# A change to a kernel

A Trainium2 kernel in raw Bass. Each change is traced through the code before it is run; then its result is given, and at the end why.

## The inputs

The reference program's inputs, by name, type and shape:

~~~text
x: float32 [2, 128, 256]
ctx_1024: float32 [2, 2048, 128]
mask_BxS2_bf1: bool [2, 2048]
L0_xattn_Wq: float32 [256, 2048]
L0_xattn_Wk: float32 [128, 1024]
L0_xattn_Wv: float32 [128, 1024]
L0_xattn_Wo: float32 [2048, 256]
L0_attn_w_q: float32 [256, 2048]
L0_attn_w_kv: float32 [256, 1024]
L0_attn_w_dense: float32 [2048, 256]
L0_ffn_gate_w: float32 [256, 16]
L0_ffn_expert_bias: float32 [16]
L0_ffn_shared_gate_w: float32 [256, 128]
L0_ffn_shared_up_w: float32 [256, 128]
L0_ffn_shared_down_w: float32 [128, 256]
L0_ffn_experts_gate_up: float32 [16, 256, 256]
L0_ffn_experts_down: float32 [16, 128, 256]
~~~

## The kernel

This version passes the check below. Parts that the changes do not touch are left out, as marked.

~~~python
from contextlib import ExitStack
import concourse.bass as bass
from concourse import mybir
ALU = mybir.AluOpType
ACT = mybir.ActivationFunctionType
AX = mybir.AxisListType
F32 = mybir.dt.float32
F32R = mybir.dt.float32r
U8 = mybir.dt.uint8
BF16 = mybir.dt.bfloat16
P = 128
NEG = -1e38
FAR = 3e38
EPS = 1e-5
def after(eng, sem, value):
    if not isinstance(value, int) or value > 0:
        eng.wait_ge(sem, value)
def later(g):
    return not isinstance(g, int) or g > 0
def perceiver_layer(nc, x, ctx_tokens, key_mask, xq_w, xk_w, xv_w, xo_w, sq_w, skv_w, sd_w,
                    gate_w, expert_bias, sh_gate_w, sh_up_w, sh_down_w, ex_gu_w, ex_down_w, out):
    B, T, H = x.shape
    _, KEYS, VIS = ctx_tokens.shape
    assert B == 2 and T == P and VIS == P and H == 2 * P
    HB = H // P
    XH = xq_w.shape[1] // P
    G = xk_w.shape[1] // P
    J = XH // G
    NBLK = KEYS // P
    CH = 512
    NCH = KEYS // CH
    SCALE = float(P) ** -0.5
    SH = sq_w.shape[1] // P
    R = skv_w.shape[1] // (2 * P)
    HR = SH // R
    E = gate_w.shape[1]
    F = ex_down_w.shape[1]
    RING = 4
    assert J == 2 and NCH == 4 and HR == 4 and F == P and E % RING == 0
    QD = 4
# ... lines 41 to 45 left out
    LAST = B * G - 1
# ... lines 47 to 54 left out
    sd_v = sd_w.rearrange("(r h p) n -> r p h n", p=P, r=R)
# ... lines 56 to 59 left out
    with ExitStack() as stack:
        def sb(name, shape, dt=F32):
            return stack.enter_context(nc.sbuf_tensor(name, shape, dt))
        def sem(name):
            return stack.enter_context(nc.semaphore(name))
# ... lines 65 to 69 left out
        ident = sb("ident", [P, P])
# ... lines 71 to 113 left out
        wq2 = blocks0[:, 0:1024]
        wkv2 = blocks0[:, 1024:1536]
        wd2 = blocks0[:, 1536:2560]
        parts_hi = ctxT_hi[:].rearrange("p b k -> p (b k)")
        parts_lo = ctxT_lo[:].rearrange("p b k -> p (b k)")
        wq2_hi, wq2_lo = parts_hi[:, 0:1024], parts_lo[:, 0:1024]
        wk2_hi, wk2_lo = (v[:, 1024:1280].rearrange("p (k e) -> p k e", k=HB) for v in (parts_hi, parts_lo))
        wk2 = wkv2.rearrange("p (k s e) -> p k s e", k=HB, s=2)[:, :, 0, :]
        wv2_raw = wkv2.rearrange("p (k s e) -> p k s e", k=HB, s=2)[:, :, 1, :]
        wv2 = blocks0[:, 2560:2816].rearrange("p (k e) -> p k e", k=HB)
        wd2_hi, wd2_lo = parts_hi[:, 1536:2560], parts_lo[:, 1536:2560]
        c2_hi = parts_hi[:, 2560:3584].rearrange("p (b n) -> p b n", b=B)
        c2_lo = parts_lo[:, 2560:3584].rearrange("p (b n) -> p b n", b=B)
        gu_hi, gu_lo = (
            v[:].rearrange("p b i d -> p (b i d)")[:, 0:RING * HB * 2 * F].rearrange("p (s n) -> p s n", s=RING)
            for v in (ctx_hi, ctx_lo))
        dn_hi, dn_lo = (v[:].rearrange("p b i d -> p (b i d)")[:, RING * HB * 2 * F:][:, 0:RING * H]
# ... lines 131 to 137 left out
        p2 = work[:, 1536:2560].rearrange("p (b h k) -> p b h k", b=B, h=HR)
# ... lines 139 to 142 left out
        ring_gu = ctx_raw[:, 0:2048].rearrange("p (s k f) -> p s k f", s=RING, k=HB)
        ring_dn = ctx_raw[:, 2048:3072].rearrange("p (s n) -> p s n", s=RING)
        sg = ctx_raw[:, 3072:3584].rearrange("p (s t) -> p s t", s=2)
        hT = ctx_raw[:, 3584:4096].rearrange("p (s t) -> p s t", s=2)
        last_psum, last2_psum = sem("last_psum"), sem("last2_psum")
        pair = [stack.enter_context(nc.psum_tensor(f"pair{i}", [P, PAIR], F32)) for i in range(2)]
        rest_banks = [stack.enter_context(nc.psum_tensor(f"bank{i}", [P, CH], F32)) for i in range(4, 8)]
        bank = [pair[i // 2][:, i % 2 * CH:(i % 2 + 1) * CH] for i in range(4)] + [v[:] for v in rest_banks]
        X_BANK = bank[0:2]
        O_BANK = [bank[4][:, p * J * T:(p + 1) * J * T] for p in range(B)]
        O_FINAL = bank[3][:, 0:J * T]
        YO_BANK, WQK_BANK, Q_BANK = bank[5], bank[6], bank[7]
        D_LAST = (bank[7], bank[1])
        CTX_BANK = [bank[i] for i in (2, 3, 4, 5, 4, 5, 4, 5)]
        TURN_BANK = [bank[i] for i in (7, 6, 0, 1, 7, 6, 0, 1)]
# ... lines 158 to 167 left out
        GU, DWN, D_END = bank[0:2], (bank[3], bank[4], bank[5], bank[7]), (bank[2], bank[6])
# ... lines 169 to 174 left out
        ln_stat, ln_pow, xn_ready = sem("ln_stat"), sem("ln_pow"), sem("xn_ready")
# ... lines 176 to 185 left out
        scores, masked, exps, turned = sem("scores"), sem("masked"), sem("exps"), sem("turned")
        landed = [sem(f"landed{b}") for b in range(B)]
        pT_hi_ready, pT_lo_ready = sem("pT_hi_ready"), sem("pT_lo_ready")
        final_psum, final_hi_ready, final_lo_ready = sem("final_psum"), sem("final_hi_ready"), sem("final_lo_ready")
        av, final_av = sem("av"), sem("final_av")
        rden_step, some_key_ready = sem("rden_step"), sem("some_key_ready")
        oT_hi_ready, oT_ready, y_psum, yT_hi_ready, yT_ready, out_psum, added = (
            sem("oT_hi_ready"), sem("oT_ready"), sem("y_psum"), sem("yT_hi_ready"), sem("yT_ready"),
            sem("out_psum"), sem("added"))
        ld_wq2, ld_wkv2, ld_wd2 = sem("ld_wq2"), sem("ld_wkv2"), sem("ld_wd2")
        wq2_hi_ready, wk2_hi_ready, wd2_hi_ready = sem("wq2_hi_ready"), sem("wk2_hi_ready"), sem("wd2_hi_ready")
        wq2_ready, wk2_ready, wd2_ready = sem("wq2_ready"), sem("wk2_ready"), sem("wd2_ready")
        wv2_ready = sem("wv2_ready")
        qa_psum, qb_psum, kv2_psum = sem("qa_psum"), sem("qb_psum"), sem("kv2_psum")
        first_q, first_kv, first_qk_ready, first_qb_ready = (
            sem("first_q"), sem("first_kv"), sem("first_qk_ready"), sem("first_qb_ready"))
        qa_ready, qb_ready, k2_ready, v2_ready = sem("qa_ready"), sem("qb_ready"), sem("k2_ready"), sem("v2_ready")
        s2_psum, s2_masked, s2_negmax, s2_exps, s2_rden, s2_probs = (
            sem("s2_psum"), sem("s2_masked"), sem("s2_negmax"), sem("s2_exps"), sem("s2_rden"), sem("s2_probs"))
        p2T_psum, p2T_ready, c2_psum, c2_hi_ready, c2_ready, d2_psum, added2 = (
            sem("p2T_psum"), sem("p2T_ready"), sem("c2_psum"), sem("c2_hi_ready"), sem("c2_ready"),
            sem("d2_psum"), sem("added2"))
        ld_gate = sem("ld_gate")
        ld_gu = [sem(f"ld_gu{i}") for i in range(RING)]
        ld_dn = [sem(f"ld_dn{i}") for i in range(RING)]
        gu_hi_ready, gu_ready = sem("gu_hi_ready"), sem("gu_ready")
        dn_hi_ready, dn_ready, h_hi_ready, h_lo_ready = (
            sem("dn_hi_ready"), sem("dn_ready"), sem("h_hi_ready"), sem("h_lo_ready"))
# ... lines 214 to 222 left out
        def _(sp):
            sp.dma_start(resid[:], x_v).then_inc(ld_x, 16)
            def load_wq(g):
                after(sp, wq_ready, g)
                sp.dma_start(wq[:], xq_v[g]).then_inc(ld_wq, 16)
            def load_wk(g):
                after(sp, wkT_psum, g)
                sp.dma_start(wk[:], xk_v[g]).then_inc(ld_wk, 16)
            def load_o(g):
                after(sp, wo_ready, g)
                sp.dma_start(wv[:], xv_v[g]).then_inc(ld_wv, 16)
                sp.dma_start(wo[:], xo_v[g]).then_inc(ld_wo, 16)
            def load_mask(p):
                b = 1 - p
                sp.dma_start(mask8[:, p, :], key_mask[b:b + 1, :].broadcast_to([P, KEYS])).then_inc(ld_mask[p], 16)
# ... lines 238 to 248 left out
            sp.dma_start(gatew[:], gate_w.rearrange("(k p) e -> p k e", p=P)).then_inc(ld_gate, 16)
# ... lines 250 to 253 left out
            def move_blocks(g, p):
                after(sp, av, 4 * (2 * g + p - 1))
                sp.wait_ge(turned, 2 * (2 * g + p) + 2)
                for r in range(QD):
                    for q in range(QD):
                        move(sp, p, q, (q + r) % QD)
# ... lines 260 to 263 left out
            with sp.Fori(1, G - 3) as g:
# ... lines 265 to 278 left out
            sp.wait_ge(landed[0], 256 * G)
            def load_qkv(r):
                after(sp, wq2_ready, r)
                sp.dma_start(wq2.rearrange("p (k e) -> p k e", k=HB), sq_v[r]).then_inc(ld_wq2, 16)
                after(sp, wv2_ready, r)
                after(sp, wk2_ready, r)
                for i in range(2):
# ... lines 286 to 293 stand in the diff
            sp.dma_start(ring_gu[:, 0, :, 0:F], sh_gate_w.rearrange("(k p) f -> p k f", p=P)).then_inc(ld_gu[0], 16)
            sp.dma_start(ring_gu[:, 0, :, F:2 * F], sh_up_w.rearrange("(k p) f -> p k f", p=P)).then_inc(ld_gu[0], 16)
            sp.dma_start(ring_dn[:, 0, :], sh_down_w).then_inc(ld_dn[0], 16)
            for m in range(1, RING):
                sp.dma_start(ring_gu[:, m], exgu_v[m - 1]).then_inc(ld_gu[m], 16)
                sp.dma_start(ring_dn[:, m, :], ex_down_w[m - 1]).then_inc(ld_dn[m], 16)
            load_qkv(1)
            with sp.Fori(1, R - 1) as r:
                load_qkv(r + 1)
                load_d(r)
            load_d(R - 1)
            def load_expert(i, s):
                m = RING * i + s
                sp.wait_ge(gu_ready, m - RING + 1)
                sp.dma_start(ring_gu[:, s], exgu_v[m - 1]).then_inc(ld_gu[s], 16)
                sp.wait_ge(dn_ready, m - RING + 1)
                sp.dma_start(ring_dn[:, s, :], ex_down_w[m - 1]).then_inc(ld_dn[s], 16)
            with sp.Fori(1, E // RING) as i:
# ... lines 312 to 314 left out
            for b in range(B):
                sp.wait_ge(added3, B * E + b + 1)
                sp.dma_start(out_v[:, b, :], resid[:, b, :]).then_inc(stored, 16)
            sp.wait_ge(stored, 16 * B)
        @block.gpsimd
        def _(pool):
            pool.memset(ident[:], 0.0).then_inc(consts, 1)
# ... lines 322 to 332 left out
            def power(b, n):
                pool.wait_ge(ln_stat, 3 * (B * n + b + 1))
                pool.tensor_tensor(rstd[:, b], var_eps[:, b], minus_half[:], ALU.pow).then_inc(ln_pow, 1)
            def rest(dst, src, hi, ready):
                pool.tensor_tensor(dst, src, hi.bitcast(F32), ALU.subtract).then_inc(ready, 1)
# ... lines 338 to 369 left out
            power(0, 0)
            power(1, 0)
# ... lines 372 to 379 left out
            with pool.Fori(2, G - 2) as g:
# ... lines 381 to 383 left out
            rest_o(G - 1)
            for c in range(4):
                rest_p(LAST - 1, 0, c)
            def split_q(r):
                pool.wait_ge(wq2_hi_ready, r + 1)
                rest(wq2_lo, wq2, wq2_hi, wq2_ready)
            def split_k(r):
                pool.wait_ge(wk2_hi_ready, r + 1)
# ... lines 392 to 428 stand in the diff
                pool.wait_ge(dn_hi_ready, RING)
                two = slice(first, first + 2)
                pool.tensor_tensor(dn_lo[:, two], ring_dn[:, two], dn_hi[:, two].bitcast(F32),
# ... lines 432 to 437 stand in the diff
            split_expert(E // RING, 0)
        @block.tensor
        def _(pe):
            def product(dst, w, x, start, stop):
                pe.matmul(dst, w[1], x[0], start=start, stop=False)
                pe.matmul(dst, w[0], x[1], start=False, stop=False)
                return pe.matmul(dst, w[0], x[0], start=False, stop=stop)
            def ctx_chunk(c):
# ... lines 446 to 449 left out
                for i in range(4):
                    blk = p * NBLK + 4 * k + i
                    last = pe.transpose(CTX_BANK[c][:, i * P:(i + 1) * P], ctx_raw[:, blk * P:(blk + 1) * P], ident[:])
                last.then_inc(ctxT_psum, 1)
            def xn_transpose(b, n, dst):
                pe.wait_ge(xn_ready, B * n + b + 1)
                for k in range(HB):
                    last = pe.transpose(dst[:, k * P:(k + 1) * P], xn[:, b, k * P:(k + 1) * P], ident[:])
                last.then_inc(xnT_psum, 1)
            def wk_transpose(g):
                pe.wait_ge(ld_wk, 16 * (g + 1))
                after(pe, qk_lo_ready, 2 * g)
                pe.transpose(WQK_BANK[:, 0:P], wk[:], ident[:]).then_inc(wkT_psum, 1)
            def q_project(g, j):
                if j == 0:
                    pe.wait_ge(wq_ready, g + 1)
                for k in range(HB):
                    cols = slice(j * P, (j + 1) * P)
                    last = product(Q_BANK.rearrange("p (b j t) -> p j b t", b=B, j=J)[:, j],
# ... lines 469 to 471 left out
                if j == J - 1:
                    last.then_inc(q_psum, 1)
            def q_fold(g):
                pe.wait_ge(wkT_ready, g + 1)
                pe.wait_ge(q_ready, g + 1)
                product(WQK_BANK[:], (wkT_hi[:], wkT_lo[:]), (qT_hi[:], qT_lo[:]), True, True).then_inc(qk_psum, 1)
            def score(g, m):
# ... lines 479 to 483 left out
                for i in range(2):
                    keys = slice((2 * h + i) * CH, (2 * h + i + 1) * CH)
                    dst = bank[2 * (m % 2) + i]
                    last = product(dst, (qk_hi[:, p, j], qk_lo[:, p, j]), (ctxT_hi[:, p, keys], ctxT_lo[:, p, keys]),
                                   True, True)
                last.then_inc(scores, 1)
            def attend(u, p, c):
                pe.wait_ge(pT_lo_ready, 4 * u + c + 1)
                dst = O_BANK[p].rearrange("p (j q t) -> p j q t", j=J, q=QD)
                for i in range(4):
                    blk = 4 * c + i
                    last = product(dst, (ctx_hi[:, p, blk], ctx_lo[:, p, blk]),
                                   (hi_block(c, i), lo_block(p, blk)), blk == 0, blk == NBLK - 1)
                last.then_inc(av, 1)
            def y_project(n, g):
                w = (wkT_hi, wkT_lo) if isinstance(g, int) and g == G - 1 else (wv_hi, wv_lo)
                pe.wait_ge(wv_ready, g + 1)
                pe.wait_ge(oT_ready, n + 1)
                after(pe, added, 2 * n)
                product(YO_BANK[:, 0:J * T], (w[0][:], w[1][:]), (oT_hi[:], oT_lo[:]),
                        True, True).then_inc(y_psum, 1)
            def out_project(n, g):
                w = (wq_hi, wq_lo) if isinstance(g, int) and g == G - 1 else (wo_hi, wo_lo)
                pe.wait_ge(wo_ready, g + 1)
                pe.wait_ge(yT_ready, n + 1)
                for j in range(J):
                    rows = slice(j * T, (j + 1) * T)
                    last = product(YO_BANK[:, j * H:(j + 1) * H], (yT_hi[:, rows], yT_lo[:, rows]),
                                   (w[0][:, j], w[1][:, j]), True, True)
                last.then_inc(out_psum, 1)
# ... lines 514 to 573 left out
            def turn_final(f):
# ... lines 575 to 580 left out
                for i in range(4):
                    cols = slice((4 * c + i) * P, (4 * c + i + 1) * P)
                    last = pe.transpose(TURN_BANK[f][:, i * P:(i + 1) * P], probs[:, j, cols], ident[:])
                last.then_inc(final_psum, 1)
            def attend_final(c):
                pe.wait_ge(final_lo_ready, 4 + c + 1)
                dst = O_FINAL.rearrange("p (j t) -> p j t", j=J)
                for i in range(4):
                    blk = 4 * c + i
                    last = product(dst, (ctx_hi[:, 1, blk], ctx_lo[:, 1, blk]),
                                   (ctxT_hi[:, :, blk * P:(blk + 1) * P], ctxT_lo[:, :, blk * P:(blk + 1) * P]),
                                   blk == 0, blk == NBLK - 1)
                last.then_inc(final_av, 1)
# ... lines 594 to 601 left out
            QA, QB, KV, D_BANK = bank[0], bank[1], bank[2], bank[7]
            SC, PC = bank[3:5], bank[5:7]
            XT = [(xnT_hi[:, k, :], xnT_lo[:, k, :]) for k in range(HB)]
            def keep_warm(where, count):
                for _ in range(count):
                    pe.matmul(where, pT_hi[:, 0, 0:P], pT_hi[:, 0, 0:CH], start=True, stop=True)
            def query(head, cols, done):
                dst, h = (QA, QB)[head // 2], head % 2
                for k in range(HB):
                    at = (k * HR + head) * P
                    last = product(dst[:, h * B * T + cols.start:h * B * T + cols.stop],
                                   (wq2_hi[:, at:at + P], wq2_lo[:, at:at + P]),
                                   [v[:, cols] for v in XT[k]], k == 0, k == HB - 1)
                if h == 1:
                    last.then_inc(done, 1)
            def queries2(r, cols):
                pe.wait_ge(wq2_ready, r + 1)
                for head in range(HR):
                    query(head, cols, (qa_psum, qb_psum)[head // 2])
            def keys_values2(r, cols, done):
                pe.wait_ge(wk2_ready, r + 1)
                pe.wait_ge(wv2_ready, r + 1)
                after(pe, v2_ready, r)
                for k in range(HB):
                    product(KV[:, cols], (wk2_hi[:, k], wk2_lo[:, k]), [v[:, cols] for v in XT[k]],
                            k == 0, k == HB - 1)
                if isinstance(r, int) and r == 0:
                    pe.wait_ge(xnT_whole, cols.stop // T)
                for b in range(cols.start // T, cols.stop // T):
                    for k in range(HB):
                        last = pe.matmul(KV[:, (B + b) * P:(B + b + 1) * P], xnT[:, k, b * T:(b + 1) * T],
                                         wv2[:, k], start=(k == 0), stop=(k == HB - 1))
                last.then_inc(done, 1)
            def scores2(r, b):
                for h in range(HR):
                    mm = pe.matmul(SC[b][:, h * P:(h + 1) * P], q2T[:, h, b * T:(b + 1) * T],
                                   k2T[:, b * T:(b + 1) * T], start=True, stop=True)
                mm.then_inc(s2_psum, 1)
            def attend2(r):
                pe.wait_ge(v2_ready, r + 1)
# ... lines 642 to 662 stand in the diff
                for b in range(0 if before else 1, B):
# ... lines 664 to 682 stand in the diff
            attend(LAST - 2, 1, 3)
            for c in range(2):
                attend_final(c)
            y_project(LAST - 2, G - 2)
            for c in range(2, 4):
                attend_final(c)
            out_project(LAST - 2, G - 2)
            attend(LAST - 1, 0, 0)
            y_project(LAST - 1, G - 1)
            attend(LAST - 1, 0, 1)
            out_project(LAST - 1, G - 1)
# ... lines 694 to 730 stand in the diff
                pe.wait_ge(gu_ready, m + 1)
                after(pe, h_ready, m - 1)
                for half in range(2):
                    for k in range(HB):
                        at = (2 * k + half) * F
                        mm = product(GU[s % 2][:, half * B * T:(half + 1) * B * T],
                                     (gu_hi[:, s, at:at + F], gu_lo[:, s, at:at + F]), XT[k], k == 0, k == HB - 1)
                mm.then_inc(gu_psum, 1)
            def down(i, s):
# ... lines 740 to 742 left out
                after(pe, added3, B * (m - (RING if isinstance(m, int) else 2) + 1))
                for b in range(B):
                    rows = slice(b * T, (b + 1) * T)
                    mm = product(DWN[s][:, b * H:(b + 1) * H], (hT_hi[:, s, rows], hT_lo[:, s, rows]),
                                 (dn_hi[:, s], dn_lo[:, s]), True, True)
                mm.then_inc(down_psum, 1)
            pe.wait_ge(ld_gate, 32)
            for b in range(B):
                pe.wait_ge(xnT_whole, B + b + 1)
                for k in range(HB):
                    mm = pe.matmul(bank[6][:, b * E:(b + 1) * E], xnT[:, k, b * T:(b + 1) * T], gatew[:, k, :],
                                   start=(k == 0), stop=(k == HB - 1))
            mm.then_inc(logits, 1)
# ... lines 756 to 770 left out
            pe.wait_ge(ld_dn[0], 16 * (E // RING + 1))
# ... lines 772 to 776 left out
        def _(act):
            act.preload_act_table(ACT.Exp)
            act.dma_start(ctx_raw[:, 0:CH], ctx_v[1, :, 0:CH]).then_inc(ld_ctx[0], 16)
            def ctx_chunk(c):
                b, k = divmod(c, NCH)
                act.wait_ge(ctxT_psum, c + 1)
                act.activation(ctxT_hi[:, b, k * CH:(k + 1) * CH], CTX_BANK[c][:], ACT.Copy).then_inc(ctxT_hi_ready, 1)
            def ctx_round(c):
                b, k = divmod(c, NCH)
                act.wait_ge(ld_ctx[c], 16)
                act.activation(ctx_hi[:, b, 4 * k:4 * k + 4].rearrange("p i d -> p (i d)"),
                               ctx_raw[:, c * CH:(c + 1) * CH], ACT.Copy).then_inc(ctx_hi_ready, 1)
            def xnT_copy(b, n, src):
                act.wait_ge(xnT_psum, B * n + b + 1)
                rows = src[:, 0:HB * P].rearrange("p (k t) -> p k t", k=HB)
                act.activation(xnT_hi[:, :, b * T:(b + 1) * T], rows, ACT.Copy).then_inc(xnT_hi_ready, 1)
                return rows
            def xnT_copy_whole(b, n, rows):
                act.wait_ge(xnT_ready, B * n + b + 1)
                act.activation(xnT[:, :, b * T:(b + 1) * T], rows, ACT.Copy).then_inc(xnT_whole, 1)
            def wkT_copy(g):
                act.wait_ge(wkT_psum, g + 1)
                act.activation(wkT_hi[:], WQK_BANK[:, 0:P], ACT.Copy).then_inc(wkT_hi_ready, 1)
            def q_copy(g):
                act.wait_ge(q_psum, g + 1)
                act.activation(qT_hi[:], Q_BANK[:], ACT.Copy).then_inc(q_hi_ready, 1)
            def fold_copy(g, p):
# ... lines 804 to 809 left out
                act.activation(qk_hi[:, p].rearrange("p j t -> p (j t)"), WQK_BANK[:, b * J * T:(b + 1) * J * T],
                               ACT.Copy).then_inc(qk_hi_ready, 1)
# ... lines 812 to 837 left out
            def oT_copy(n, src, p, done, count):
# ... lines 839 to 841 left out
                act.activation(oT_hi[:], src, ACT.Copy, scale=some_key[:, p]).then_inc(oT_hi_ready, 1)
            def yT_copy(n):
                act.wait_ge(y_psum, n + 1)
                act.activation(yT_hi[:], YO_BANK[:, 0:J * T], ACT.Copy).then_inc(yT_hi_ready, 1)
            def oT_unit(u, p):
                oT_copy(u, O_BANK[p], p, av, 4 * (u + 1))
# ... lines 848 to 876 left out
            def final_hi(f):
                act.wait_ge(final_psum, f + 1)
                act.activation(turned_block(f, 0), TURN_BANK[f], ACT.Copy).then_inc(final_hi_ready, 1)
# ... lines 880 to 907 left out
            with act.Fori(2, G - 2) as g:
                group(g, True, True, True)
            group(G - 2, False, True, True)
            group(G - 1, False, False, True, last=True)
# ... lines 912 to 916 left out
                final_hi(f)
            p_round(G - 1, 0, 0)
            oT_unit(LAST - 2, 1)
            p_round(G - 1, 0, 1)
            yT_copy(LAST - 2)
            p_round(G - 1, 0, 2)
            p_round(G - 1, 0, 3)
# ... lines 924 to 937 stand in the diff
                act.wait_ge(s2_negmax, 2 * r + b + 1)
                for h in range(HR):
                    act.activation(p2[:, b, h], p2[:, b, h], ACT.Exp, bias=nm2[:, b, h:h + 1],
                                   accum_out=ds2[:, b, h:h + 1]).then_inc(s2_exps, 1)
            def copy_c(r):
                for b in range(B):
                    act.wait_ge(c2_psum, 2 * r + b + 1)
                    act.activation(c2_hi[:, b], PC[b][:], ACT.Copy).then_inc(c2_hi_ready, 1)
            def group2(r, before, behind):
                if before:
                    exps2(r, 0)
                if before:
# ... lines 950 to 982 stand in the diff
                act.activation(sg[:, s % 2], GU[s % 2][:, 0:B * T], ACT.Silu).then_inc(silu_ready, 1)
            rows = [xnT_copy(b, 2, (bank[2], bank[5])[b]) for b in range(B)]
            for b in range(B):
                xnT_copy_whole(b, 2, rows[b])
            act.wait_ge(logits, 1)
            act.activation(sc.rearrange("p b e -> p (b e)"), bank[6][:, 0:B * E], ACT.Exp,
                           scale=-1.0).then_inc(gate_exp, 1)
            def round_gu(m, s, fill):
                act.wait_ge(gu_psum, m - RING + 1)
                act.wait_ge(ld_gu[s], fill)
                act.activation(gu_hi[:, s], ring_gu[:, s].rearrange("p k f -> p (k f)"),
                               ACT.Copy).then_inc(gu_hi_ready, 1)
            def round_dn(m, s, fill):
                act.wait_ge(down_psum, m - RING + 1)
                act.wait_ge(ld_dn[s], fill)
                act.activation(dn_hi[:, s], ring_dn[:, s], ACT.Copy).then_inc(dn_hi_ready, 1)
            def unit(i, s, gu_on, dn_on):
                m = RING * i + s
                silu(m, s)
                if gu_on:
                    t, turn = (s + 3) % RING, i + (s + 3) // RING
                    round_gu(m + 3, t, 16 * turn + (32 if t == 0 else 16))
                act.wait_ge(h_ready, m + 1)
                act.activation(hT_hi[:, s], hT[:, s % 2], ACT.Copy).then_inc(h_hi_ready, 1)
# ... lines 1007 to 1018 left out
        def _(dve):
# ... lines 1020 to 1026 left out
            def norm_apply(b, n):
                dve.wait_ge(ln_pow, B * n + b + 1)
                after(dve, xnT_psum, B * (n - 1) + b + 1)
                dve.tensor_scalar(xn[:, b, :], resid[:, b, :], meanvar[:, b, 0:1], rstd[:, b],
                                  ALU.subtract, ALU.mult).then_inc(xn_ready, 1)
            def xnT_rest(b, n, src):
                dve.wait_ge(xnT_hi_ready, B * n + b + 1)
                dve.tensor_tensor(xnT_lo[:, :, b * T:(b + 1) * T], src[:, 0:HB * P].rearrange("p (k t) -> p k t", k=HB),
                                  xnT_hi[:, :, b * T:(b + 1) * T].bitcast(F32), ALU.subtract).then_inc(xnT_ready, 1)
            def ctx_chunk(c):
                b, k = divmod(c, NCH)
                dve.wait_ge(ctxT_hi_ready, c + 1)
                cols = slice(k * CH, (k + 1) * CH)
# ... lines 1040 to 1047 left out
            def rest_of(lo, src, hi, hi_ready, count, ready):
                dve.wait_ge(hi_ready, count + 1)
                dve.tensor_tensor(lo[:], src[:, 0:lo.shape[1]], hi[:].bitcast(F32), ALU.subtract).then_inc(ready, 1)
# ... lines 1051 to 1087 left out
            def oT_rest(n, src, p):
                dve.wait_ge(oT_hi_ready, n + 1)
                dve.scalar_tensor_tensor(oT_lo[:], src, some_key[:, p], oT_hi[:].bitcast(F32),
                                         ALU.mult, ALU.subtract).then_inc(oT_ready, 1)
            def yT_rest(n):
                rest_of(yT_lo, YO_BANK, yT_hi, yT_hi_ready, n, yT_ready)
            def add_out(n, u, p):
# ... lines 1095 to 1097 left out
                for j in range(J):
                    if j:
                        dve.wait_ge(added, 2 * n + 1)
                    dve.scalar_tensor_tensor(resid[:, b, :], YO_BANK[:, j * H:(j + 1) * H], rden[:, p, j:j + 1],
                                             resid[:, b, :], ALU.mult, ALU.add).then_inc(added, 1)
            def group(g, fold_on, out_on, last=False):
# ... lines 1104 to 1108 left out
                if out_on:
                    oT_rest(2 * (g - 2) + 1, O_BANK[1], 1)
                mask_pair(g, 1)
                mask_pair(g, 2)
                if fold_on:
                    q_rest(g + 1)
                    wkT_rest(g + 1)
                if out_on:
                    yT_rest(2 * (g - 2) + 1)
                mask_pair(g, 3)
# ... lines 1119 to 1129 stand in the diff
                yT_rest(2 * (g - 1))
                mask_pair(g, 7)
                if not last:
                    turn(g, 2)
                    turn(g, 3)
            def final_lo(f):
                dve.wait_ge(final_hi_ready, f + 1)
                dve.tensor_tensor(turned_block(f, 1), TURN_BANK[f], turned_block(f, 0).bitcast(F32),
                                  ALU.subtract).then_inc(final_lo_ready, 1)
            QB, KV, D_BANK = bank[1], bank[2], bank[7]
            SC, PC = bank[3:5], bank[5:7]
            def first_qb(b, done, count, ready):
                cols = slice(b * T, (b + 1) * T)
                dve.wait_ge(done, count)
                dve.tensor_copy(q2T[:, 2:4, cols],
                                QB[:].rearrange("p (h t) -> p h t", h=2)[:, :, cols]).then_inc(ready, 1)
            def scale2(r, b):
                dve.wait_ge(s2_psum, 2 * r + b + 1)
                dve.scalar_tensor_tensor(p2[:, b], SC[b][:].rearrange("p (h k) -> p h k", h=HR), SCALE,
                                         causal[:].unsqueeze(1).broadcast_to([P, HR, P]),
                                         ALU.mult, ALU.add).then_inc(s2_masked, 1)
            def max2(r, b):
                dve.wait_ge(s2_masked, 2 * r + b + 1)
                dve.tensor_reduce(nm2[:, b], p2[:, b], AX.X, ALU.max, negate=True).then_inc(s2_negmax, 1)
            def round_to(hi, raw, ready):
                dve.tensor_copy(hi, raw).then_inc(ready, 1)
# ... lines 1156 to 1159 left out
            def round_kv(r):
                after(dve, kv2_psum, r)
                dve.wait_ge(ld_wkv2, 32 * (r + 1))
                round_to(wk2_hi, wk2, wk2_hi_ready)
                dve.tensor_copy(wv2, wv2_raw).then_inc(wv2_ready, 1)
            def round_d(r):
                after(dve, d2_psum, r)
                dve.wait_ge(ld_wd2, 16 * (r + 1))
                round_to(wd2_hi, wd2, wd2_hi_ready)
# ... lines 1169 to 1211 left out
            with dve.Fori(2, G - 1) as g:
                group(g, True, True)
            group(G - 1, False, True, last=True)
            for f in range(2):
                final_lo(f)
            add_out(LAST - 3, LAST - 3, 0)
            denominators(LAST - 1, 0)
            for f in range(2, 8):
                final_lo(f)
            oT_rest(LAST - 2, O_BANK[1], 1)
            yT_rest(LAST - 2)
            add_out(LAST - 2, LAST - 2, 1)
            denominators(LAST, 1)
            oT_rest(LAST - 1, O_FINAL, 1)
            yT_rest(LAST - 1)
            dve.wait_ge(added, 2 * (LAST - 1))
            add_out(LAST - 1, LAST, 1)
# ... lines 1229 to 1247 stand in the diff
                dve.wait_ge(qb_psum, r + 1)
                dve.tensor_copy(q2T[:, 2:4].rearrange("p h t -> p (h t)"), QB[:]).then_inc(qb_ready, 1)
            def copy_v(r):
                after(dve, c2_psum, 2 * r)
                dve.wait_ge(k2_ready, r + 1)
                dve.tensor_copy(v2.rearrange("p b d -> p (b d)"), KV[:, B * P:2 * B * P]).then_inc(v2_ready, 1)
            def rest_c(r):
                for b in range(B):
                    dve.wait_ge(c2_hi_ready, 2 * r + b + 1)
                    dve.tensor_tensor(c2_lo[:, b], PC[b][:], c2_hi[:, b].bitcast(F32),
                                      ALU.subtract).then_inc(c2_ready, 1)
            def add2(r):
                dve.wait_ge(d2_psum, r + 1)
                rows = resid[:].rearrange("p b n -> p (b n)")
                dve.tensor_tensor(rows, D_BANK[:], rows, ALU.add).then_inc(added2, 1)
            def group2(r, before, behind, split):
                for b in range(0 if before else 1, B):
                    scale2(r, b)
                    max2(r, b)
                copy_v(r)
                if before:
                    rest_c(r - 1)
                for b in range(B):
                    dve.wait_ge(s2_exps, HR * (2 * r + b + 1))
# ... lines 1272 to 1284 stand in the diff
            group2(0, False, True, True)
            with dve.Fori(1, R - 2) as r:
# ... lines 1287 to 1313 stand in the diff
                return v.broadcast_to([P, B, E])
            flow = [0]
            def chained(ins):
                flow[0] += 1
                ins.then_inc(route_step, 1)
                dve.wait_ge(route_step, flow[0])
            def gated(m, s):
# ... lines 1321 to 1356 left out
            def unit(i, s, dn_on):
# ... lines 1358 to 1366 left out
                if dn_on:
                    dve.wait_ge(dn_hi_ready, m + 2)
# ... lines 1369 to 1413 left out
~~~

## The check

Each version is built for the chip and then run in the instruction-level simulator with its race detector on. The run must end, and the outputs must be finite and agree with the reference within bounds. A version can fail by a data race, a semaphore race, a deadlock, NaN or inf, wrong values, a read of memory that it has not written, or a refusal by the build. The simulator fills memory that was never written with NaN and refuses most reads of bytes that still belong to an earlier tile.

## Change 1, to the kernel above

~~~diff
--- before.py
+++ after.py
@@ -286,8 +286,13 @@
                     sp.dma_start(wkv2.rearrange("p (k s e) -> p k s e", k=HB, s=2)[:, :, i, :],
                                  skv_v[r, i]).then_inc(ld_wkv2, 16)
             def load_d(r):
-                after(sp, wd2_ready, r)
-                sp.dma_start(wd2.rearrange("p (h n) -> p h n", h=HR), sd_v[r]).then_inc(ld_wd2, 16)
+                if isinstance(r, int) and r == R - 1:
+                    sp.wait_ge(wq2_ready, R)
+                    dst = wq2
+                else:
+                    after(sp, wd2_ready, r)
+                    dst = wd2
+                sp.dma_start(dst.rearrange("p (h n) -> p h n", h=HR), sd_v[r]).then_inc(ld_wd2, 16)
             load_qkv(0)
             load_d(0)
             sp.wait_ge(landed[1], 256 * (G - 1))
@@ -392,37 +397,41 @@
                 rest(wk2_lo, wk2, wk2_hi, wk2_ready)
             def split_d(r):
                 pool.wait_ge(wd2_hi_ready, r + 1)
-                rest(wd2_lo, wd2, wd2_hi, wd2_ready)
+                if isinstance(r, int) and r == R - 1:
+                    rest(wq2_lo, wq2, wq2_hi, wd2_ready)
+                else:
+                    rest(wd2_lo, wd2, wd2_hi, wd2_ready)
             def normalise(r):
                 for b in range(B):
                     pool.wait_ge(s2_rden, 2 * r + b + 1)
                     pool.tensor_tensor(p2[:, b], p2[:, b], rd2[:, b].unsqueeze(2).broadcast_to([P, HR, P]),
                                        ALU.mult).then_inc(s2_probs, 1)
-            power(0, 1)
             split_q(0)
             split_k(0)
+            power(0, 1)
+            pool.wait_ge(xn_ready, B + 1)
             split_d(0)
             power(1, 1)
+            pool.wait_ge(xn_ready, 2 * B)
             split_q(1)
             split_k(1)
             normalise(0)
             split_q(2)
             split_k(2)
-            with pool.Fori(1, R - 2) as r:
+            def split_expert(i, s):
+                pool.wait_ge(gu_hi_ready, RING * i + s + 1)
+                rest(gu_lo[:, s], ring_gu[:, s].rearrange("p k f -> p (k f)"), gu_hi[:, s], gu_ready)
+            for r in range(1, R - 2):
                 normalise(r)
                 split_q(r + 2)
                 split_k(r + 2)
                 split_d(r)
-            for r in range(R - 2, R):
-                normalise(r)
-                split_d(r)
-            def split_expert(i, s):
-                pool.wait_ge(gu_hi_ready, RING * i + s + 1)
-                rest(gu_lo[:, s], ring_gu[:, s].rearrange("p k f -> p (k f)"), gu_hi[:, s], gu_ready)
+            normalise(R - 2)
             split_expert(0, 0)
             split_expert(0, 1)
-            for b in range(B):
-                power(b, 2)
+            split_d(R - 2)
+            split_d(R - 1)
+            normalise(R - 1)
             split_expert(0, 2)
             split_expert(0, 3)
             def split_down(first):
@@ -432,6 +441,8 @@
                                    ALU.subtract).then_inc(dn_ready, 2)
             split_down(0)
             split_down(2)
+            for b in range(B):
+                power(b, 2)
             with pool.Fori(1, E // RING) as i:
                 for s in range(RING):
                     split_expert(i, s)
@@ -642,21 +653,33 @@
                 for b in range(B):
                     pe.wait_ge(p2T_ready, 2 * r + b + 1)
                     pe.matmul(PC[b][:], v2[:, b], p2T[:, b], start=True, stop=True).then_inc(c2_psum, 1)
-            def dense2(r, last=False):
+            def dense2(r):
                 pe.wait_ge(wd2_ready, r + 1)
                 for b in range(B):
                     pe.wait_ge(c2_ready, 2 * r + b + 1)
                     for h in range(HR):
                         cols = slice(h * P, (h + 1) * P)
-                        dst = D_LAST[b] if last else D_BANK
-                        mm = product(dst[:, b * H:(b + 1) * H], (c2_hi[:, b, cols], c2_lo[:, b, cols]),
+                        mm = product(D_BANK[:, b * H:(b + 1) * H], (c2_hi[:, b, cols], c2_lo[:, b, cols]),
                                      (wd2_hi[:, h * H:(h + 1) * H], wd2_lo[:, h * H:(h + 1) * H]),
                                      h == 0, h == HR - 1)
-                    if last:
-                        mm.then_inc(last2_psum, 1)
-                if not last:
-                    mm.then_inc(d2_psum, 1)
-            def group2(r, before, behind):
+                mm.then_inc(d2_psum, 1)
+            def dense_end(r, b):
+                hi, lo = (wq2_hi, wq2_lo) if r == R - 1 else (wd2_hi, wd2_lo)
+                pe.wait_ge(wd2_ready, r + 1)
+                pe.wait_ge(c2_ready, 2 * r + b + 1)
+                for h in range(HR):
+                    cols = slice(h * P, (h + 1) * P)
+                    mm = product(D_LAST[b][:, b * H:(b + 1) * H], (c2_hi[:, b, cols], c2_lo[:, b, cols]),
+                                 (hi[:, h * H:(h + 1) * H], lo[:, h * H:(h + 1) * H]),
+                                 r == R - 2 and h == 0, r == R - 1 and h == HR - 1)
+                if r == R - 1:
+                    mm.then_inc(last2_psum, 1)
+            def turn2(r, b):
+                pe.wait_ge(s2_probs, 2 * r + b + 1)
+                for h in range(HR):
+                    mm = pe.transpose(PC[b][:, h * P:(h + 1) * P], p2[:, b, h], ident[:])
+                mm.then_inc(p2T_psum, 1)
+            def group2(r, before):
                 pe.wait_ge(qa_ready, r + 1)
                 pe.wait_ge(qb_ready, r + 1)
                 pe.wait_ge(k2_ready, r + 1)
@@ -664,19 +687,27 @@
                     scores2(r, b)
                 if before:
                     attend2(r - 1)
-                if not behind:
-                    keep_warm(QA, 8)
-                if behind:
-                    queries2(r + 1, both)
+                queries2(r + 1, both)
                 if before:
                     dense2(r - 1)
-                if behind:
-                    keys_values2(r + 1, both, kv2_psum)
+                keys_values2(r + 1, both, kv2_psum)
                 for b in range(B):
-                    pe.wait_ge(s2_probs, 2 * r + b + 1)
-                    for h in range(HR):
-                        mm = pe.transpose(PC[b][:, h * P:(h + 1) * P], p2[:, b, h], ident[:])
-                    mm.then_inc(p2T_psum, 1)
+                    turn2(r, b)
+            def last_group2():
+                pe.wait_ge(qa_ready, R)
+                pe.wait_ge(qb_ready, R)
+                pe.wait_ge(k2_ready, R)
+                for b in range(B):
+                    scores2(R - 1, b)
+                attend2(R - 2)
+                keep_warm(QA, 8)
+                for b in range(B):
+                    dense_end(R - 2, b)
+                    turn2(R - 1, b)
+                attend2(R - 1)
+                keep_warm(QA, 1)
+                for b in range(B):
+                    dense_end(R - 1, b)
             both, of = slice(0, B * T), [slice(b * T, (b + 1) * T) for b in range(B)]
             for f in range(4, 8):
                 turn_final(f)
@@ -694,37 +725,31 @@
             attend(LAST - 1, 0, 2)
             attend(LAST - 1, 0, 3)
             xn_transpose(0, 1, WQK_BANK)
+            y_project(LAST, G - 1)
             pe.wait_ge(xnT_ready, B + 1)
             pe.wait_ge(wq2_ready, 1)
             query(0, of[0], first_q)
-            y_project(LAST, G - 1)
             query(1, of[0], first_q)
+            out_project(LAST, G - 1)
             query(2, of[0], first_q)
-            out_project(LAST, G - 1)
             query(3, of[0], first_q)
             keys_values2(0, of[0], first_kv)
-            keep_warm(bank[4], 2)
+            xn_transpose(1, 1, WQK_BANK)
+            keep_warm(bank[4], 1)
             pe.wait_ge(first_qk_ready, 2)
             pe.wait_ge(first_qb_ready, 1)
             scores2(0, 0)
-            keep_warm(bank[4], 1)
-            xn_transpose(1, 1, WQK_BANK)
-            keep_warm(bank[4], 5)
             pe.wait_ge(xnT_ready, 2 * B)
             queries2(0, of[1])
             keys_values2(0, of[1], kv2_psum)
-            group2(0, False, True)
+            group2(0, False)
             with pe.Fori(1, R - 1) as r:
-                group2(r, True, True)
-            group2(R - 1, True, False)
-            keep_warm(QA, 2)
-            attend2(R - 1)
-            keep_warm(QA, 4)
-            dense2(R - 1, last=True)
-            keep_warm(QA, 9)
+                group2(r, True)
+            last_group2()
+            keep_warm(QA, 5)
             for b in range(B):
                 xn_transpose(b, 2, (bank[2], bank[5])[b])
-            keep_warm(QA, 5)
+                keep_warm(QA, 2)
             pe.wait_ge(xnT_ready, 3 * B)
             def gate_up(i, s):
                 m = RING * i + s
@@ -924,14 +949,20 @@
             oT_copy(LAST - 1, O_FINAL, 1, final_av, 4)
             act.wait_ge(ld_wq2, 16)
             act.activation(wq2_hi, wq2, ACT.Copy).then_inc(wq2_hi_ready, 1)
+            act.wait_ge(ld_wkv2, 32)
+            act.activation(wk2_hi, wk2, ACT.Copy).then_inc(wk2_hi_ready, 1)
+            act.activation(wv2, wv2_raw, ACT.Copy).then_inc(wv2_ready, 1)
             yT_copy(LAST - 1)
+            act.wait_ge(ld_wd2, 16)
+            act.activation(wd2_hi, wd2, ACT.Copy).then_inc(wd2_hi_ready, 1)
             QA, KV, PC = bank[0], bank[2], bank[5:7]
             def q_half(cols):
                 return QA[:].rearrange("p (h t) -> p h t", h=2)[:, :, cols]
-            def copy_qk(r):
+            def copy_q(r):
                 after(act, s2_psum, 2 * r)
                 act.wait_ge(qa_psum, r + 1)
                 act.activation(q2T[:, 0:2].rearrange("p h t -> p (h t)"), QA[:], ACT.Copy).then_inc(qa_ready, 1)
+            def copy_k(r):
                 act.wait_ge(kv2_psum, r + 1)
                 act.activation(k2T, KV[:, 0:B * T], ACT.Copy).then_inc(k2_ready, 1)
             def exps2(r, b):
@@ -950,33 +981,44 @@
                     copy_c(r - 1)
                 exps2(r, 1)
                 if behind:
-                    copy_qk(r + 1)
+                    copy_q(r + 1)
+                if r == 1:
+                    for s in range(RING):
+                        act.wait_ge(ld_gu[s], 32 if s == 0 else 16)
+                        act.activation(gu_hi[:, s], ring_gu[:, s].rearrange("p k f -> p (k f)"),
+                                       ACT.Copy).then_inc(gu_hi_ready, 1)
+                if r == R - 2:
+                    for s in range(RING):
+                        act.wait_ge(ld_dn[s], 16)
+                        act.activation(dn_hi[:, s], ring_dn[:, s], ACT.Copy).then_inc(dn_hi_ready, 1)
+                    act.wait_ge(qb_psum, R)
+                    act.wait_ge(ld_wd2, 16 * R)
+                    act.activation(wq2_hi, wq2, ACT.Copy).then_inc(wd2_hi_ready, 1)
+                if behind:
+                    copy_k(r + 1)
                 for b in range(B):
                     act.wait_ge(p2T_psum, 2 * r + b + 1)
                     act.activation(p2T[:, b], PC[b][:], ACT.Copy).then_inc(p2T_ready, 1)
+            oT_unit(LAST - 1, 0)
             xnT_rows = xnT_copy(0, 1, WQK_BANK)
-            oT_unit(LAST - 1, 0)
+            yT_copy(LAST)
             xnT_copy_whole(0, 1, xnT_rows)
-            yT_copy(LAST)
             act.wait_ge(first_q, 1)
             act.activation(q2T[:, 0:2, 0:T], q_half(slice(0, T)), ACT.Copy).then_inc(first_qk_ready, 1)
             act.wait_ge(first_kv, 1)
             act.activation(k2T[:, 0:T], KV[:, 0:T], ACT.Copy).then_inc(first_qk_ready, 1)
             xnT_rows = xnT_copy(1, 1, WQK_BANK)
+            xnT_copy_whole(1, 1, xnT_rows)
             exps2(0, 0)
-            xnT_copy_whole(1, 1, xnT_rows)
             act.wait_ge(qa_psum, 1)
             act.activation(q2T[:, 0:2, T:2 * T], q_half(slice(T, 2 * T)), ACT.Copy).then_inc(qa_ready, 1)
             act.wait_ge(kv2_psum, 1)
             act.activation(k2T[:, T:2 * T], KV[:, T:2 * T], ACT.Copy).then_inc(k2_ready, 1)
             group2(0, False, True)
-            with act.Fori(1, R - 1) as r:
+            for r in range(1, R - 1):
                 group2(r, True, True)
             group2(R - 1, True, False)
             copy_c(R - 1)
-            for s in range(RING):
-                act.wait_ge(ld_dn[s], 16)
-                act.activation(dn_hi[:, s], ring_dn[:, s], ACT.Copy).then_inc(dn_hi_ready, 1)
             def silu(m, s):
                 after(act, h_ready, m - 1)
                 act.wait_ge(gu_psum, m + 1)
@@ -1119,11 +1161,11 @@
                 turn(g, 0)
                 turn(g, 1)
                 mask_pair(g, 4)
+                oT_rest(2 * (g - 1), O_BANK[0], 0)
                 if out_on:
                     add_out(2 * (g - 2) + 1, 2 * (g - 2) + 1, 1)
                 denominators(2 * (g - 1) + 1, 1)
                 mask_pair(g, 5)
-                oT_rest(2 * (g - 1), O_BANK[0], 0)
                 if fold_on:
                     fold_rest(g + 1, 0)
                 mask_pair(g, 6)
@@ -1229,19 +1271,17 @@
             dve.wait_ge(added, 2 * LAST)
             norm_stats(0, 1)
             norm_apply(0, 1)
+            oT_rest(LAST, O_BANK[0], 0)
             xnT_rest(0, 1, WQK_BANK)
-            oT_rest(LAST, O_BANK[0], 0)
-            round_kv(0)
             yT_rest(LAST)
-            round_d(0)
             add_out(LAST, LAST - 1, 0)
             dve.wait_ge(added, 2 * (LAST + 1))
             norm_stats(1, 1)
             first_qb(0, first_q, 2, first_qb_ready)
             norm_apply(1, 1)
+            xnT_rest(1, 1, WQK_BANK)
             scale2(0, 0)
             max2(0, 0)
-            xnT_rest(1, 1, WQK_BANK)
             first_qb(1, qb_psum, 1, qb_ready)
             def copy_qb(r):
                 after(dve, s2_psum, 2 * r)
@@ -1272,13 +1312,13 @@
                     dve.reciprocal(rd2[:, b], ds2[:, b]).then_inc(s2_rden, 1)
                 if split:
                     round_q(r + 2)
-                if before:
+                if before and behind:
                     add2(r - 1)
                 if behind:
                     copy_qb(r + 1)
                 if split:
                     round_kv(r + 2)
-                if before:
+                if before and behind:
                     round_d(r)
             round_q(1)
             round_kv(1)
@@ -1287,27 +1327,20 @@
                 group2(r, True, True, True)
             group2(R - 2, True, True, False)
             group2(R - 1, True, False, False)
-            def round_gu(s):
-                dve.wait_ge(ld_gu[s], 32 if s == 0 else 16)
-                dve.tensor_copy(gu_hi[:, s], ring_gu[:, s].rearrange("p k f -> p (k f)")).then_inc(gu_hi_ready, 1)
             def finish_rows(b):
                 dve.wait_ge(last2_psum, b + 1)
-                dve.wait_ge(added2, R - 1)
+                dve.wait_ge(added2, R - 2)
                 dve.tensor_tensor(resid[:, b, :], D_LAST[b][:, b * H:(b + 1) * H], resid[:, b, :],
                                   ALU.add).then_inc(added2, 1)
-                dve.wait_ge(added2, R + b)
+                dve.wait_ge(added2, R - 1 + b)
                 norm_stats(b, 2)
             rest_c(R - 1)
-            round_gu(0)
-            round_gu(1)
             finish_rows(0)
-            round_gu(2)
             finish_rows(1)
             for b in range(B):
                 norm_apply(b, 2)
             for b in range(B):
                 xnT_rest(b, 2, (bank[2], bank[5])[b])
-            round_gu(3)
             biased, eq, cand, hot1, hot2, comb = (route[:, i] for i in range(1, 7))
             top1, at1, top2, at2, total, rtotal = (r1[:, i] for i in range(6))
             def wide(v):
~~~

### Trace

1. Hunks in order.
- SP `load_d`: the last load goes to `wq2` after `wq2_ready >= R`, still on `ld_wd2`.
- Pool: `split_d(R-1)` makes `wq2_lo`; `power`, `split_expert`, `split_down` and `normalise` are reordered, with two `xn_ready` waits, and the loop is unrolled.
- PE: `dense_end` accumulates two rounds in `D_LAST` (banks 7 and 1); `turn2` and `last_group2` are new; the opening order and the `keep_warm` counts change.
- - ACT: first rounding of `wk2` and `wd2` and first copy of `wv2`; `copy_qk` is split; in round 1 it fills `gu_hi`; in round R-2 it fills `dn_hi` and rounds `wq2` with `wd2_hi_ready`.
- DVE: `oT_rest` moves up, `round_kv(0)`, `round_d(0)` and `round_gu` go, `add2` and `round_d` need `behind`, and the `added2` counts drop by one.

2. SP counts. The loop ends with r = R-2: `load_qkv(R-1)`, then `load_d(R-2)`, which waits `wd2_ready >= R-2`. Next comes `load_d(R-1)`, which waits `wq2_ready >= R`. Pool's trip r = R-3 issues `split_q(R-1)`, then `split_k(R-1)`, then `split_d(R-3)`. The wait of `load_d(R-2)` is met by that `split_d(R-3)`, and `wq2_ready` reached R earlier in the same trip. So the second load is issued at once behind the first. The overwrite of raw `wq2` is safe, because its readers are the rounding and `split_q(R-1)`, both behind that count.

3. Are two loads in flight on one semaphore? Before, `load_d(R-1)` waited `wd2_ready >= R-1`, which followed the rounding of load R-2. Now nothing separates them. DVE's `round_d(R-2)` waits `ld_wd2 >= 16 * (R - 1)`. At that time the increments of load R-2 and of load R-1 both can arrive. The Trainium skill's DMA page states that two DMAs in flight sharing a semaphore let such a wait pass before the first has fully landed, and that one queue does not order them. The wait can be met by a mixture of increments, with `wd2` partly stale. This suspicion stays open as a fault.

4. Who increments `wd2_hi_ready`? ACT gives 1 for round 0. DVE gives one each in `group2(1)` to `group2(R-2)`, so after round R-3 the value is R-2. Two increments remain: DVE's `round_d(R-2)` and ACT's `act.activation(wq2_hi, wq2, ACT.Copy).then_inc(wd2_hi_ready, 1)`. Pool waits `>= R-1` for `split_d(R-2)` and `>= R` for `split_d(R-1)`.

5. Is ACT's increment behind DVE's? ACT in round R-2 waits `ld_gu`/`ld_dn` counts, `qb_psum >= R` and `ld_wd2 >= 16 * R`. `qb_psum` reaches R in PE's `queries2(R-1)`, before `dense2(R-3)`. DVE's `round_d(R-2)` waits `after(dve, d2_psum, r)`, and the R-2th `d2_psum` comes from that later `dense2(R-3)`. The load count depends on SP and Pool only, by step 2, and not on the rounding of R-2. `copy_q(R-1)` needs `s2_psum` and `qa_psum`, which also precede. No edge runs from DVE's rounding to ACT's. ACT may raise the value to R-1 first.

6. Consequence: Pool, after `normalise(R-2)` and two `split_expert`, can pass `wd2_hi_ready >= R-1` on ACT's increment. It then reads `wd2_hi` of round R-3 or while DVE writes it. `normalise(R-2)` needs only `s2_rden`, issued by DVE before `round_d(R-2)`, so it does not close the gap. The same wait can be met by increments of two engines.

7. First-round roundings. ACT raises `wk2_hi_ready`, `wv2_ready` and `wd2_hi_ready` to 1. DVE's `round_kv(1)` waits `kv2_psum >= 1`, which PE raises only after `wk2_ready >= 1` and `wv2_ready >= 1`; `round_d(1)` waits `d2_psum >= 1`, after `wd2_ready >= 1`. Those two engines are ordered there. Space: `ctxT_hi` as `parts_hi` was last read by `attend_final`, and ACT has passed `oT_copy(LAST - 1, O_FINAL, 1, final_av, 4)`; its inner wait is left out.

8. Accumulation in `D_LAST`. Start is set at r = R-2, h = 0 only, in bank 7 for b = 0 and bank 1 for b = 1. In between PE writes banks 5, 6 and 0, so no other `first_mm` clears these bits. Bank 7's last reader is `add2(R-3)` in DVE's round R-2, ahead of `rest_c(R-2)`, whose `c2_ready` PE awaits. Bank 1's last reader is `copy_qb(R-1)`, behind `qb_ready >= R`. `added2` then totals R-2, and `finish_rows` waits R-2 and R-1+b: this agrees.

9. Overwriting `wq2_hi` and `wq2_lo`: PE's last query reads are done at `qb_psum >= R`, and Pool's write follows ACT's by `wd2_hi_ready >= R`. These data reuses hold.

10. Deadlock. ACT in R-2 needs `wq2_ready` R, made in Pool's trip R-3 from DVE's `round_q(R-1)` in round R-3; `qb_psum` R precedes ACT's `copy_k` on PE. PE's `dense_end(R-2, 0)` needs `split_d(R-2)`, which stands before `normalise(R-1)`; that in turn needs exps, scores and `attend2(R-2)`, whose PE work is already issued. `split_expert(0, 0)` has its `gu_hi_ready` from round 1. No cycle appears. `dn_hi_ready` reaches RING in round R-2, before `split_down`.

11. Opening order: `xn_transpose(1, 1, WQK_BANK)` comes after `keys_values2(0, of[0])`, which waits `xnT_whole >= 1`, so ACT's late read of the bank is finished. Both copies of row 1 now precede `exps2(0, 0)`, which needs only `s2_negmax`; no circle.

12. Weighing. Steps 3 and 5 give two waits that unintended increments can meet: `ld_wd2` at 16(R-1) and `wd2_hi_ready` at R-1. Neither is guaranteed to give wrong numbers on one timing, but the orderings are absent. The stale reads that could follow are secondary to the shared counts. The expected first report is a semaphore race, around the R-2 load or its rounding.

Verdict before the run: it fails with a semaphore race (chance of passing: 12 in 100).

### Result

The version failed with a semaphore race.

~~~text
SemaphoreRace: DVE (I-3545) waits for semaphore $170 ld_wd2 >= 48, which can be met by SP (I-357) (incremented it to 48) and also by SP (I-361) (incremented it to 64): on hardware the wait may pass after either.
~~~

## Trying a fix

Steps 3 and 5 hold. In the message, 48 is DVE's 16 * (R - 1) and 64 SP's last load, so R = 4. One SP wait for DVE's rounding, `wd2_hi_ready` at R - 1, before that load orders both counts, since ACT's rounding needs that load.

~~~diff
--- before.py
+++ after.py
@@ -289,4 +289,5 @@
                 if isinstance(r, int) and r == R - 1:
                     sp.wait_ge(wq2_ready, R)
+                    sp.wait_ge(wd2_hi_ready, R - 1)
                     dst = wq2
                 else:
~~~

The last load now follows DVE's wait for 48, and ACT's increment of `wd2_hi_ready` follows DVE's, so Pool's wait at R - 1 closes too. The risk is a circle while ACT holds back `copy_k`. DVE's `round_d(R - 2)` needs `dense2(R - 3)` and `copy_qb(R - 1)`, whose inputs precede that ACT wait, so none appears. A second fault in the reordered opening or in a left-out line remains possible. Chance of passing: 77 in 100.

The patched version passed the check.

The pass bears out that the wait closes both counts in the simulator; the patched version was not run on a chip. It cures the fault, and gives up the overlap of load R-1 with load R-2 and its rounding. Putting `after(sp, wd2_ready, r)` ahead of both branches would likely order the same events, one Pool step later. No run tested any other hunk alone.

## Why change 1 failed

The deciding rule is in the message and on the Trainium skill's DMA page: a DMA adds its 16 as separate +1s, so two in flight on one semaphore can meet a wait early. An increment that a wait did not count is safe behind that wait or behind the counted ones. `after(sp, wd2_ready, r)` gave that order before. A chip can be harmed: `round_d(R-2)` could round a partly landed `wd2`.

The trace in hindsight. The forecast was right, and step 3 decided it.

Step 5 does not hold in full, though the text before the try says that it does. Two phrases in it are false. ACT awaits the `ld_gu` counts in round 1, and with R = 4 round R-2 is round 2, where it awaits only those of `ld_dn` and `ld_wd2` among the loads. The other is "The load count depends on SP and Pool only". Pool's `split_q` waits `wq2_hi_ready`, raised by DVE's `round_q`, as step 10 itself says. The missing edge from `round_d(R-2)` to ACT still stands.

The second fault, steps 4 to 6, is a wait on `wd2_hi_ready` open to DVE and to ACT. The message does not show it. The patched version lacks it, since ACT's increment now comes behind DVE's. Its passing run also agrees with steps 8 to 11, in the simulator only. Step 7 rested partly on a left-out wait in `oT_copy`.

To carry over. When a change sends one load of a series to another buffer and replaces the wait that held it back, check whether the previous load can still be in flight on the same semaphore, and whether the "rounded" count now has two engines raising it in no fixed order.
